# A change to a kernel

A Trainium2 kernel in raw Bass. Each change is traced through the code before it is run; then its result is given, and at the end why.

## The inputs

The reference program's inputs, by name, type and shape:

~~~text
x: float32 [6250, 128]
src: int32 [206250]
dst: int32 [206250]
edge_weight: float32 [206250]
L0_gnn_W: float32 [128, 128]
L0_gnn_W_gate: float32 [128, 1]
L0_gnn_b_gate: float32 [1]
L1_gnn_W: float32 [128, 128]
L1_gnn_b: float32 [128]
L2_gnn_W_msg: float32 [256, 128]
L2_gnn_b_msg: float32 [128]
L2_gnn_W_upd: float32 [256, 128]
L2_gnn_b_upd: float32 [128]
L3_gnn_hyperedge_weight: float32 [6250]
L3_gnn_W: float32 [128, 128]
L3_gnn_b: float32 [128]
L3_gnn_gamma: float32 [128]
L3_gnn_beta: float32 [128]
~~~

## The kernel

This version passes the check below. Parts that the changes do not touch are left out, as marked.

~~~python
from contextlib import ExitStack
import concourse.bass as bass
import numpy as np
from concourse import mybir
from concourse.bass import IndirectOffsetOnAxis
F32, I32, BF16, F16 = mybir.dt.float32, mybir.dt.int32, mybir.dt.bfloat16, mybir.dt.float16
ALU = mybir.AluOpType
ACT = mybir.ActivationFunctionType
AX = mybir.AxisListType
P = 128
NODES, EDGES = 6250, 206250
TILES = -(-NODES // P)
LAST = NODES - (TILES - 1) * P
WD = 2
WCOLS = WD * TILES
GROUPS = 25
WINDOWS = GROUPS * P
HOT = 8
TILE_HOTS = P // WD // HOT
HALF = HOT // 2
PAIRS = HOT // 2
WEIGHTS = 2
HOT_SLOTS = 3
ALIGN = 16
SAMPLES = 102
# ... lines 26 to 35 left out
BATCH = 5
BATCHES = -(-GROUPS // BATCH)
LOT_BANKS = (3, 6, 7)
THREE = -(-TILES // 3)
PARTS = 2 * P + 2
EPS = 1e-5
SLOTS = 6
LAP = 2 * SLOTS
W_UP, H_UP = 256.0, 64.0
W_MAX, W0_MAX = 2.0, 4.0
SET = 7
# ... lines 47 to 52 stand in the diff
    if isinstance(j, int):
        return t[:, j]
    return t[:, bass.ds(j, 1)].rearrange("p a f -> p (a f)")
def slab(t, j):
    if isinstance(j, int):
        return t[j]
    return t[bass.ds(j, 1)].rearrange("a p n -> (a p) n")
def on(j, lag=0):
# ... lines 61 to 68 stand in the diff
    return (c // 2 + 2) % (SLOTS // 2)
def tiles_loop(eng, body, lag):
# ... lines 71 to 78 left out
def batch(m):
    return range(m * BATCH, min(m * BATCH + BATCH, GROUPS))
def hot_at(c, h):
    return (c * TILE_HOTS + h) % HOT_SLOTS
# ... lines 83 to 99 left out
def gnn_kernel(nc, x, src, dst, edge_weight, w0, wg0, bg0, w1, b1, wm, bm, wu, bu, hyper, w3, b3, gamma, beta, out):
    ctx = ExitStack()
    with ctx:
        sems = {}
        def s(name):
            if name not in sems:
                sems[name] = ctx.enter_context(nc.semaphore(name))
            return sems[name]
        place = [16512]
        def at(name, shape, dt, offset):
            size = int(np.prod(shape[1:])) * ESIZE[dt]
            return nc.alloc_sbuf_tensor_at(name, shape, dt, offset=offset), offset + -(-size // 32) * 32
        def keep(name, shape, dt):
            t, place[0] = at(name, shape, dt, place[0])
            return t
        src_pad = nc.dram_tensor("src_pad", (PADDED,), I32).ap()
# ... lines 116 to 121 stand in the diff
        ident = keep("ident", [P, P], F32)
        minus16 = keep("minus16", [P, P], F16)
        w0g = keep("w0g", [P, P + 1], F32)
        w1t = keep("w1t", [P, P], F32)
        w3s = keep("w3s", [P, P], F32)
        w_h = keep("w_h", [P, 2, P], F32)
        w_s = keep("w_s", [P, P], F32)
        b1s = keep("b1s", [P, P], F32)
        bus = keep("bus", [P, P], F32)
# ... lines 131 to 137 stand in the diff
        indeg = keep("indeg", [P, TILES], F32)
        binv = keep("binv", [P, TILES], F32)
        hyp = keep("hyp", [P, TILES], F32)
        t49 = keep("t49", [P, 3, TILES], F32)
        small = keep("small", [P, SLOTS, 8], F32)
# ... lines 143 to 159 stand in the diff
        tab, r = at("tab", [P, SAMPLES, 3, ALIGN], I32, o)
        hot_b, r = at("hot_b", [P, SAMPLES // 2, P, 2], BF16, r)
        hot_g, r = at("hot_g", [P, SAMPLES // 2, GROUPS, 2], BF16, r)
        rec, _ = at("rec", [P, GROUPS, BLOCKS, 3, ALIGN], I32, o)
# ... lines 164 to 168 left out
        before, r = at("before", [P, P], F32, r)
        ones, r = at("ones", [P, P], F32, r)
        diff, r = at("diff", [P, P], I32, r)
        hrows, r = at("hrows", [P, P], F32, r)
# ... lines 173 to 178 stand in the diff
        code, r = at("code", [P, BATCH, P], F32, r)
        w_run, o = at("w_run", [P, RUN], F32, o)
# ... lines 181 to 183 left out
        ri, o = at("ri", [P, 2, BATCH, P], I32, o)
# ... lines 185 to 188 left out
        hist, o = at("hist", [P, GROUPS], F32, o)
        tot, o = at("tot", [P, 3, GROUPS], F32, o)
        bad, o = at("bad", [P, 8], F32, o)
        first, o = at("first", [P, GROUPS], I32, o)
        basei, o = at("basei", [P, GROUPS], I32, o)
        basef, o = at("basef", [P, GROUPS], F32, o)
# ... lines 195 to 229 left out
        ps = ctx.enter_context(nc.psum_tensor("ps", [P, 8, 512], F32))
# ... lines 231 to 234 left out
        def two_tiles(j):
            cols = by_source.rearrange("i p j a d -> p i j (a d)")
            return cols[:, :, j] if isinstance(j, int) else cols[:, :, bass.ds(j, 1)].rearrange("p i j n -> p i (j n)")
# ... lines 238 to 249 left out
        def counts_stored(eng):
            eng.wait_ge(s("stored0"), 16 * 25)
            eng.wait_ge(s("stored1"), 16 * 24)
        @block.sync
        def _(sp):
            def run_in(to, of, over, done, nth):
                tail = P - P // 4
                sp.dma_start(to[0:tail, 0:RUN + over], bass.AP(of.tensor, 0, [[RUN, tail], [1, RUN + over]])).then_inc(s(done), 16)
                sp.wait_ge(s("run_pads"), nth)
                sp.dma_start(to[tail:FILLED, 0:RUN + over], bass.AP(of.tensor, tail * RUN, [[RUN, FILLED - tail], [1, RUN + over]])).then_inc(s(done), 16)
                sp.dma_start(to[FILLED:FILLED + 1, 0:EDGES - FILLED * RUN], vec(of[FILLED * RUN:EDGES])).then_inc(s(done), 16)
# ... lines 261 to 264 left out
            sp.wait_ge(s("x_zero"), 1)
            sp.dma_start(X[0:LAST, TILES - 1, :], x[(TILES - 1) * P:NODES]).then_inc(s("x_in"), 16)
# ... lines 267 to 279 stand in the diff
                sp.wait_ge(s("g_parts"), c + 1)
                tiles = slice(c * SET, (c + 1) * SET)
# ... lines 282 to 296 stand in the diff
                    for a, b in ((1, dst_pad), (0, src_pad), (0, w_pad)):
                        sp.dma_start(vec(b[EDGES:PADDED]), pad_rows[0:1, a, :]).then_inc(s("pad_in"), 16)
                    sp.wait_ge(s("pad_in"), 96)
                    for ph in range(5):
# ... lines 301 to 319 stand in the diff
                            return
                        q = load_at(ph, c) % SLOTS
                        if ph < 4:
                            if later(j, SLOTS):
                                sp.wait_ge(s(f"sum_done{ph}"), j - (SLOTS - 1))
                            elif ph > 1:
                                sp.wait_ge(s(f"sum_done{ph - 1}"), TILES - SLOTS + 1 + c)
                            sp.dma_start(a_tiles[:, q].rearrange("p (i a) d -> p i (a d)", a=2), two_tiles(j)).then_inc(s(f"a_in{q}"), 16)
                        elif c % 2 == 0:
                            if later(j, SLOTS):
# ... lines 330 to 333 left out
                            pair = rows[c // 2] if isinstance(j, int) else rows[bass.ds(k * (SLOTS // 2) + c // 2, 1)].rearrange("i p n -> (i p) n")
                            sp.dma_start_transpose(a_turned[:, pair_at(c)].rearrange("d j a p -> d (j a) p"), pair).then_inc(s(f"turned_in{pair_at(c)}"), 16)
                    tiles_loop(sp, step, 0)
            def general_sum(ph):
                sp.wait_ge(s("g_rows_all"), ph + 1)
                sp.dma_start(h_dram.rearrange("(i p) f -> p i f", p=P), rows_all[:]).then_inc(s("g_table"), 16)
                with sp.Fori(0, CHUNKS) as c:
                    sp.wait_ge(s("g_free"), c + (ph * (CHUNKS + 1) + 1))
                    for a, b in enumerate((src_pad, dst_pad, w_pad)):
                        sp.dma_start(edge_in[:, a:a + 1], b[bass.ds(c * P, P)].rearrange("(a b) -> a b", b=1)).then_inc(s("g_in"), 16)
# ... lines 344 to 351 left out
        def _(pool):
# ... lines 353 to 355 left out
            g.iota(basei[:], pattern=[[-TILES * WD * P, GROUPS]], base=0, channel_multiplier=-TILES * WD).then_inc(s("iotas"), 1)
# ... lines 357 to 365 left out
            for n in range(GROUPS):
                g.indirect_dma_start(out=rec[:, n].rearrange("p k a b -> p (k a b)"), out_offset=None, in_=table,
# ... lines 368 to 376 stand in the diff
            interleave(0)
            interleave(1)
# ... lines 379 to 388 left out
            def layers(general):
                if not general:
                    return
                pool.wait_ge(s("keys_in"), 16 * BATCHES)
# ... lines 393 to 403 left out
        def _(pe):
            mm, tr = nc.tensor.matmul, nc.tensor.transpose
            pe.wait_ge(s("hot_samples"), 1)
            for f in range(SAMPLES):
                last = mm(ps[:, 2, 0:GROUPS], hot_b[:, f // 2, :, f % 2], hot_g[:, f // 2, :, f % 2], start=f == 0, stop=f == SAMPLES - 1)
            last.then_inc(s("hist_ps"), 1)
# ... lines 410 to 417 left out
            mm(ps[:, 3, 32:32 + GROUPS], ones[:], hist[:], start=True, stop=True).then_inc(s("hist_ps"), 1)
# ... lines 419 to 421 left out
            mm(ps[:, 1, 2 * P:3 * P], wraw[:, 6], wraw[:, 3], start=True, stop=True).then_inc(s("w_ps"), 1)
            for j in range(TILES + 1):
# ... lines 424 to 428 left out
                if j >= 1:
                    t, lot = j - 1, (j - 1) // 3
                    pe.wait_ge(s("h0_copied"), t + 1)
                    if lot >= 3 and t % 3 == 0:
                        pe.wait_ge(s("h0_done"), (lot - 2) * 3)
                    mm(ps[:, LOT_BANKS[lot % 3], (t % 3) * (P + 1):(t % 3 + 1) * (P + 1)], hts0[:, t % SLOTS], w0g[:], start=True, stop=True).then_inc(s("h0_mm"), 1)
                if j == 7:
                    pe.wait_ge(s("bad"), 1)
                    mm(ps[:, 0, 0:1], ones[:], bad[:, 7:8], start=True, stop=True).then_inc(s("bad_ps"), 1)
            def general_sum(ph):
                with pe.Fori(0, CHUNKS) as c:
                    with pe.Fori(0, TILES) as j:
# ... lines 441 to 459 stand in the diff
                        pe.wait_ge(s("hi_done"), n - 1)
                        take_high(*before_at(b, c, u))
                    if later(j, 1) or u >= 3:
                        pe.wait_ge(s("lo_done"), n - 2)
                    h, bank = hot_at(c, u // 2), 2 * unit_at(c, u)
                    for v in range(HALF):
                        win = (u % 2) * HALF + v
                        into = lambda k: ps[:, bank + k, 0:HALF * WCOLS].rearrange("p (i x) -> p i x", i=TILES)[:, :, v * WD:(v + 1) * WD]
                        rows_ = hot_r[:, h, win // 2, :, win % 2]
                        codes = lambda a: hot_c[:, h, win // 2, a, :, win % 2].rearrange("p (i d) -> p i d", i=TILES)
                        mm(into(0), rows_, codes(0), start=v == 0, stop=True, skip_group_check=True)
# ... lines 471 to 489 stand in the diff
                    tiles_loop(pe, build, 0)
# ... lines 491 to 499 stand in the diff
                        q = c % SLOTS
                        if on(j) and not general:
# ... lines 502 to 505 left out
                            if later(j, 2):
                                pe.wait_ge(s(f"low_ready{ph}"), j - 1)
                                pe.wait_ge(s(f"agg_ready{ph}"), j - 1)
                            for i in range(TILES):
                                last = mm(ps[:, c % 2, 0:PARTS], a_slot(ph, c, i), moving[:, i], start=i == 0, stop=i == TILES - 1)
                            last.then_inc(s(f"sum_done{ph}"), 1)
                        if ph != 3 and on(j, 1):
                            t, d = j - 1, c - 1
                            pe.wait_ge(s(f"agg_ready{ph}"), t + 1)
                            if later(t, 2):
# ... lines 516 to 520 left out
                        if ph != 3 and on(j, 2):
# ... lines 522 to 526 left out
                            if ph == 1:
                                last = mm(o[:, 0:P], aggt[:, d % SLOTS, 0], w1t[:], start=True, stop=True)
                            elif ph == 2:
                                mm(o[:, 0:P], aggt[:, d % SLOTS, 0], w_s[:], start=True, stop=True)
                                last = mm(o[:, 0:2 * P], aggt[:, d % SLOTS, 1], w_h[:].rearrange("p a f -> p (a f)"), start=False, stop=True, skip_group_check=True)
                            else:
                                last = mm(o[:, 0:P], w3s[:], aggt[:, d % SLOTS, 0], start=True, stop=True)
                            last.then_inc(s(f"mm_done{ph}"), 1)
                    if general:
                        general_sum(ph)
                    else:
                        pe.wait_ge(s(f"h_ready{ph}"), SET if ph == 1 else TILES)
# ... lines 539 to 549 left out
        def _(dve):
# ... lines 551 to 575 left out
            def norm(ph):
                c = Chain(dve, s("norm"), ph * 3)
                half = lambda a: stats[:, :, a]
# ... lines 579 to 592 left out
            for j in range(TILES):
                last = v.bn_stats(stats[:, j], X[:, j])
# ... lines 595 to 610 left out
            v.tensor_scalar(first[:], tot[:, 1], -1.0, 0.0, ALU.add, ALU.max).then_inc(s("first_ready"), 1)
# ... lines 612 to 635 left out
            def edge_keys(m, at_step):
                lot, n = batch(m), len(batch(m))
# ... lines 638 to 643 left out
                if at_step == 1:
                    ch.wait(done["src"])
                    if m:
                        dve.wait_ge(s("keys_in"), 16 * m)
                    v.tensor_copy(pre[:, 0:n, 0], ri[:, 0, 0:n])
                    done["codes"] = ch.mark(v.scalar_tensor_tensor(four(code[:, 0:n]), field(1), float(TILES), four(ri[:, 1, 0:n]), ALU.mult, ALU.add))
                if at_step == 2:
# ... lines 651 to 654 left out
                    done["high"] = ch.mark(v.tensor_scalar(four(pre_w[:, 0]), field(2).bitcast(F32), W_UP, None, ALU.mult))
                if at_step == 3:
                    ch.wait(done["high"])
                    v.scalar_tensor_tensor(four(pre_w[:, 1]), field(2).bitcast(F32), W_UP, four(pre_w[:, 0]), ALU.mult, ALU.subtract)
                    v.tensor_scalar(pre[:, 0:n, 1], code[:, 0:n], -1.0, 255.0, ALU.max, ALU.min).then_inc(s("pre"), 1)
            for j in range(TILES + SET + 3):
# ... lines 661 to 667 left out
                if m in range(BATCHES):
                    edge_keys(m, at_step)
                for c in range(SET):
# ... lines 671 to 678 stand in the diff
                v.tensor_scalar(t49[:, 0], indeg[:], 1.0, None, ALU.max)
                c(v.tensor_scalar(t49[:, 1], indeg[:], 0.0, None, ALU.is_gt))
                c(v.reciprocal(t49[:, 2], t49[:, 0]))
                c(v.tensor_tensor(binv[:], t49[:, 2], t49[:, 1], ALU.mult))
            def general_sum(ph):
                to, of = (0, 1) if ph in (0, 4) else (1, 0)
                v.memset(acc[:], 0.0).then_inc(s("g_free"), 1)
                dve.wait_ge(s("g_free"), ph * (CHUNKS + 1) + 1)
                with dve.Fori(0, CHUNKS) as n:
                    c = Chain(dve, s("g_chain"), (n + ph * CHUNKS) * 2)
                    dve.wait_ge(s("g_in"), (n + (ph * CHUNKS + 1)) * 48)
# ... lines 690 to 693 left out
                    c(v.tensor_copy(keys[:, 0:1], edge_in[:, to:to + 1]))
                    v.tensor_scalar(pick[:], edge_in[:, of:of + 1], float(NODES - 1), None, ALU.min).then_inc(s("g_pick"), 1)
# ... lines 696 to 698 left out
                    with dve.Fori(0, TILES) as j:
                        v.tensor_scalar(one_hot[:], gio[:], keys[:, bass.ds(j + 2, 1)], keys[:, 1:2], ALU.is_equal, ALU.mult).then_inc(s("g_hot"), 1)
# ... lines 701 to 703 left out
            def layers(general):
                def hots(j, k, c, h):
                    b = hot_at(c, h)
# ... lines 707 to 737 stand in the diff
                    dve.wait_ge(s("g_zero"), 1)
                    v.tensor_scalar(rows_all[:, :, 0:P], H0[:], 1.0 / H_UP, None, ALU.mult).then_inc(s("g_rows_all"), 1)
                    general_sum(0)
                    v.tensor_tensor(X[:], X[:], acc[:, :, 0:P], ALU.add).then_inc(s("g_x"), 1)
                    dve.wait_ge(s("g_x"), 1)
# ... lines 743 to 760 stand in the diff
                        v.tensor_copy(to, hbig[:, c % 2]).then_inc(s(f"split_hi{ph}"), 1)
                        dve.wait_ge(s(f"split_hi{ph}"), c + 1)
                        if c >= 2:
                            dve.wait_ge(s(f"h_ready{ph}"), c - 1)
                        v.tensor_tensor(dbig[:, c % 2], hbig[:, c % 2], to, ALU.subtract).then_inc(s(f"split_d{ph}"), 1)
                def next_rows(ph, j, c):
                    at_ = lambda n: (j - n, (c - n) % SLOTS)
                    part = lambda to, t, a, z: to[:, t, a:z] if isinstance(t, int) else to[:, bass.ds(t, 1), a:z].rearrange("p a f -> p (a f)")
                    col = lambda to, t: to[:, t:t + 1] if isinstance(t, int) else to[:, bass.ds(t, 1)]
                    to = Hb if ph == 1 else Ha
                    if on(j, 5):
                        t, z = at_(5)
                        dve.wait_ge(s("new_row"), t + 1 + (ph - 1) * TILES)
                        v.tensor_scalar(part(to, t, 0, P), hnew[:, z, 0], 1.0, None, ALU.mult).then_inc(s("new_high"), 1)
# ... lines 775 to 780 left out
                    if on(j, 5):
                        t, z = at_(5)
                        dve.wait_ge(s("new_high"), t + 1 + (ph - 1) * TILES)
                        v.tensor_tensor(hnew[:, z, 1], hnew[:, z, 0], part(to, t, 0, P), ALU.subtract).then_inc(s("new_rest"), 1)
# ... lines 785 to 787 left out
                    if on(j, 4):
                        t, z = at_(4)
                        v.reciprocal(col(rstd, t), sds[:, z:z + 1]).then_inc(s("row_inv"), 1)
                        dve.wait_ge(s("row_inv"), t + 1 + (ph - 1) * TILES)
                        v.scalar_tensor_tensor(col(nmr, t), mvs[:, z, 0:1], -1.0, col(rstd, t), ALU.mult, ALU.mult).then_inc(s("row_norm"), 1)
                e = Chain(dve, s("g_after")) if general else None
                for ph in (1, 2, 3, 4):
                    if ph == 1 or (general and ph < 4):
# ... lines 796 to 798 left out
                        if general:
                            if ph == 1:
                                v.memset(rows_all[:, :, P:P + 1], 1.0).then_inc(s("g_ones"), 1)
                            dve.wait_ge(s("g_h"), TILES * ph)
# ... lines 803 to 808 stand in the diff
                            c1 = Chain(dve, s("dve_b"))
                            c1(v.tensor_copy(Hb[:, :, 2 * P], hyp[:]))
                            c1(v.tensor_tensor(t49[:, 0], hyp[:], Hb[:, :, 2 * P], ALU.subtract))
                            c1(v.tensor_scalar(Hb[:, :, 2 * P + 1], t49[:, 0], LOW, None, ALU.mult))
                    if general:
# ... lines 814 to 817 left out
                        if ph == 3:
                            v.tensor_copy(rows_all[:, :, P], hyp[:])
                            v.tensor_tensor(rows_all[:, :, 0:P], acc[:, :, 0:P], binv[:].unsqueeze(2).to_broadcast([P, TILES, P]), ALU.mult).then_inc(s("g_rows_all"), 1)
# ... lines 821 to 827 left out
                    def step(j, k, c, ph=ph):
                        q = c % SLOTS
                        if general and on(j):
# ... lines 831 to 833 left out
                            if ph == 4:
                                over = dinv[:, j:j + 1] if isinstance(j, int) else dinv[:, bass.ds(j, 1)]
                                v.tensor_scalar(agg[:, q], mine, over, None, ALU.mult).then_inc(s("agg_ready4"), 1)
                            else:
                                v.tensor_copy(agg[:, q], mine).then_inc(s(f"agg_ready{ph}"), 1)
                        if on(j) and not general:
# ... lines 840 to 856 left out
                            else:
# ... lines 858 to 866 left out
                                v.tensor_scalar(agg[:, q], upd[:, q, 0], m[:, 3:4], m[:, 4:5], ALU.mult, ALU.mult).then_inc(s(f"agg_ready{ph}"), 1)
                        if ph in (1, 2) and on(j, 2):
# ... lines 869 to 871 left out
                            if ph == 1:
                                v.tensor_tensor(row(X, t), row(X, t), o[:, 0:P], ALU.add).then_inc(s("upd_done1"), 1)
                                dve.wait_ge(s("upd_done1"), t + 1)
                                last = v.tensor_tensor(row(X, t), row(X, t), b1s[:], ALU.add)
                            else:
# ... lines 877 to 882 left out
                                last = v.tensor_tensor(row(X, t), row(X, t), bus[:], ALU.add)
# ... lines 884 to 887 left out
                            else:
                                last.then_inc(s("x_new"), 1)
# ... lines 890 to 899 left out
            for n, (a, z) in enumerate(lots):
                last = v.bn_stats(stats[:, n], flat[:, a:z])
# ... lines 902 to 909 left out
            v.tensor_tensor(fin[:, 7:8], cols[:, 3:4], fin[:, 6:7], ALU.subtract).then_inc(s("batch"), 1)
# ... lines 911 to 916 left out
        def _(act):
# ... lines 918 to 925 left out
            for to, of in ((w0g[:, 0:P], w0), (w0g[:, P:P + 1], wg0), (w3s[:], w3), (w_h[:, 0], wu[0:P]),
# ... lines 927 to 930 left out
                act.dma_start(to, of).then_inc(s("weights_in"), 16)
# ... lines 932 to 935 left out
            a.copy(tab[:, :, 0], src_run[:].rearrange("p (n b) -> p n b", b=ALIGN)).then_inc(s("tab_src"), 1)
            std(0)
            act.wait_ge(s("eps"), 1)
            for j in range(TILES + 6):
# ... lines 940 to 943 left out
                if j >= 6:
                    t, lot = j - 6, (j - 6) // 3
                    if t % 3 == 0:
                        act.wait_ge(s("gated"), lot + 1)
                    o = ps[:, LOT_BANKS[lot % 3], (t % 3) * (P + 1):(t % 3 + 1) * (P + 1)]
                    a.activation(H0[:, t], o[:, 0:P], ACT.Copy, scale=gates[:, t:t + 1]).then_inc(s("h0_done"), 1)
                lot, part = divmod(j - 5, 3)
                if lot in range(THREE) and part == 0:
                    n = min(3, TILES - 3 * lot)
                    act.wait_ge(s("h0_mm"), 3 * lot + n)
                    o = ps[:, LOT_BANKS[lot % 3], 0:n * (P + 1)].rearrange("p (t f) -> p t f", t=n)
                    a.activation(gates[:, 3 * lot:3 * lot + n], o[:, :, P], ACT.Sigmoid, bias=cols[:, 4:5]).then_inc(s("gated"), 1)
# ... lines 956 to 962 stand in the diff
                        if later(j, 1) or u >= 2:
                            act.wait_ge(s("low_left"), j * HALVES + (u - 1))
# ... lines 965 to 978 stand in the diff
                        low_parts(0, TILES - 1, u)
                def next_rows(ph, j, c):
# ... lines 981 to 990 left out
                    if on(j, 5):
                        t, z = j - 5, (c - 5) % SLOTS
                        to = Hb if ph == 1 else Ha
                        lo = to[:, t, P:2 * P] if isinstance(t, int) else to[:, bass.ds(t, 1), P:2 * P].rearrange("p a f -> p (a f)")
                        a.activation(lo, hnew[:, z, 1], ACT.Copy, scale=LOW).then_inc(s(f"h_ready{ph + 1}"), 1)
                for ph in (1, 2, 3, 4):
                    if ph == 1 or (general and ph < 4):
                        std(ph)
                        if general:
                            with act.Fori(0, TILES) as i:
                                to = rows_all[:, bass.ds(i, 1), 0:P].rearrange("p a f -> p (a f)")
                                relu_row(to, i).then_inc(s("g_h"), 1)
                    if ph == 1 and not general:
                        if ph == 1:
                            counts_stored(act)
                        for c in range(SET + 1):
                            if c < SET:
                                if c >= 2:
                                    act.wait_ge(s(f"split_d{ph}"), c - 1)
                                for i in range(SET):
                                    last = relu_row(hbig[:, c % 2, i], c * SET + i)
                                last.then_inc(s(f"split_h{ph}"), 1)
                            if c:
                                act.wait_ge(s(f"split_d{ph}"), c)
                                a.activation(Ha[:, (c - 1) * SET:c * SET, P:2 * P], dbig[:, (c - 1) % 2], ACT.Copy, scale=LOW).then_inc(s(f"h_ready{ph}"), 1)
                    def step(j, k, c, ph=ph):
# ... lines 1017 to 1022 left out
                        if on(j) and not general:
# ... lines 1024 to 1028 left out
                            a.activation(low[:, q], ps[:, c % 2, P:2 * P], ACT.Copy, scale=1.0 / LOW).then_inc(s(f"low_ready{ph}"), 1)
                        if ph != 3 and on(j, 1):
# ... lines 1031 to 1035 left out
                            a.copy(aggt[:, d % SLOTS, 0:n].rearrange("p a f -> p (a f)"), ps[:, 4 + d % 2, 0:n * P]).then_inc(s(f"aggt_ready{ph}"), 1)
                        if ph in (1, 2) and not general:
                            next_rows(ph, j, c)
                        if ph == 3 and on(j, 1):
# ... lines 1040 to 1042 left out
                            a.activation(lo, upd[:, d % SLOTS, 1], ACT.Copy, scale=LOW).then_inc(s("h_ready4"), 1)
# ... lines 1044 to 1075 left out
~~~

## The check

Each version is built for the chip and then run in the instruction-level simulator with its race detector on. The run must end, and the outputs must be finite and agree with the reference within bounds. A version can fail by a data race, a semaphore race, a deadlock, NaN or inf, wrong values, a read of memory that it has not written, or a refusal by the build. The simulator fills memory that was never written with NaN and refuses most reads of bytes that still belong to an earlier tile.

## Change 1, to the kernel above

~~~diff
--- before.py
+++ after.py
@@ -47,6 +47,12 @@
 FOURS = -(-TILES // 4)
 HALVES = 2 * TILE_HOTS
 FULL = TILES + TILES % 2
+PARTED = FULL + WEIGHTS * TILES
+FIRST = 6
+HALF_TILES = (range(0, 4 * FIRST), range(4 * FIRST, TILES))
+HOMES = (((0, 1), (2, 3)), ((4, 5), (0, 2)), ((1, 3), (4, 0)), ((5, 2), (1, 4)), ((3, 0), (5, 1)), ((2, 4), (3, 5)))
+KEYS = 2 * P
+GROUP_WORDS = KEYS + WEIGHTS * P
 SET_COLS = HALF * WD
 ESIZE = {F32: 4, I32: 4, BF16: 2, F16: 2}
 def row(t, j):
@@ -61,8 +67,14 @@
     return not isinstance(j, int) or 0 <= j - lag < TILES
 def later(j, n):
     return not isinstance(j, int) or j >= n
-def summed_at(h):
-    return range(2 * h, min(2 * h + 2, FOURS))
+def fours_at(c, h):
+    if c % 2:
+        return range(h - 1, h) if 1 <= h <= FIRST else range(0)
+    return range(FIRST + h, FIRST + h + 1) if FIRST + h < FOURS else range(0)
+def pair_of(k, c):
+    return k * (SLOTS // 2) + c // 2
+def home(c, half):
+    return HOMES[c // 2 % len(HOMES)][c % 2][half]
 def load_at(ph, c):
     return (ph - 1) * TILES + c
 def pair_at(c):
@@ -116,6 +128,7 @@
         dst_pad = nc.dram_tensor("dst_pad", (PADDED,), I32).ap()
         w_pad = nc.dram_tensor("w_pad", (PADDED,), I32).ap()
         table = nc.dram_tensor("edge_table", (ROWS, 3 * ALIGN), I32).ap()
+        groups = nc.dram_tensor("edge_groups", (GROUPS + 1, P, GROUP_WORDS), F16).ap()
         by_source = nc.dram_tensor("counts_by_source", (FULL // 2, P, TILES, 2, P), F16).ap()
         g_dram = nc.dram_tensor("gated_parts", (TILES, P, 2 * P), F16).ap()
         X = keep("X", [P, TILES, P], F32)
@@ -131,7 +144,6 @@
         bmu = keep("bmu", [P, P], F32)
         cols = keep("cols", [P, 8], F32)
         stats = keep("stats", [P, TILES, 6], F32)
-        mv = keep("mv", [P, TILES, 2], F32)
         rstd = keep("rstd", [P, TILES], F32)
         nmr = keep("nmr", [P, TILES], F32)
         extra = keep("extra", [P, TILES, 2], F32)
@@ -143,17 +155,16 @@
         flag = keep("flag", [P, 1], I32)
         fin = keep("fin", [P, 8], F32)
         base0 = place[0]
-        meta, o = at("meta", [P, GROUPS, 2, P // 2, 2], F16, base0)
-        meta_w, o = at("meta_w", [P, WINDOWS // 2, WEIGHTS, 2], F16, o)
+        meta, o = at("meta", [P, 2, GROUP_WORDS], F16, base0)
         iota_r, o = at("iota_r", [P, P, 2], F16, o)
         iota_c, o = at("iota_c", [P, TILES, WD, 2], F16, o)
         base1 = o
         hot_r, o = at("hot_r", [P, HOT_SLOTS, PAIRS, P, 2], F16, o)
         hot_c, o = at("hot_c", [P, HOT_SLOTS, PAIRS, 1 + WEIGHTS, WCOLS, 2], F16, o)
-        stage, o = at("stage", [P, 2, 1 + WEIGHTS, FULL, P], F16, o)
+        stage, o = at("stage", [P, 2, PARTED, P], F16, o)
         wt_at = o
-        wt, o = at("wt", [P, 2, WEIGHTS, TILES, P], F16, o)
-        g_in, o = at("g_in", [P, 2, 2 * P], F16, o)
+        wt, o = at("wt", [P, 6, WEIGHTS, len(HALF_TILES[1]), P], F16, o)
+        g_in, o = at("g_in", [P, 4, 2 * P], F16, o)
         assert o <= nc.sbuf_usable_end, o
         H0, o = at("H0", [P, TILES, P], F32, base1)
         assert o <= base0 + 60 * 1024
@@ -173,6 +184,8 @@
         dst_run, r = at("dst_run", [P, RUN + 1], I32, r)
         assert r <= wt_at, (r, wt_at)
         G, o = at("G", [P, TILES, 2, P], F16, wt_at)
+        keys_b, o = at("keys_b", [P, 2, BATCH, KEYS], F16, o)
+        weights_b, o = at("weights_b", [P, 2, BATCH, WEIGHTS * P], F16, o)
         pre, r = at("pre", [P, BATCH, 2, P], F16, o)
         pre_w, r = at("pre_w", [P, WEIGHTS, BATCH, P], F16, r)
         turned_w, r = at("turned_w", [P, WEIGHTS, BATCH * P], F16, r)
@@ -267,13 +280,21 @@
             sp.wait_ge(s("tab_keys"), 1)
             sp.wait_ge(s("tab_src"), 1)
             sp.dma_start(table.rearrange("(p n) a -> p (n a)", p=P), tab[:].rearrange("p n a b -> p (n a b)")).then_inc(s("table_in"), 16)
+            def store_groups(m):
+                lot = batch(m)
+                sp.wait_ge(s("meta_w"), m + 1)
+                sp.wait_ge(s("keys_in"), 16 * (m + 1))
+                to = groups[lot.start:lot.stop].rearrange("n e x -> e n x")
+                sp.dma_start(to[:, :, 0:KEYS], keys_b[:, m % 2]).then_inc(s("meta_stored"), 16)
+                sp.dma_start(to[:, :, KEYS:], weights_b[:, m % 2]).then_inc(s("meta_stored"), 16)
             def turn_keys(m):
-                lot = batch(m)
                 sp.wait_ge(s("pre"), m + 1)
-                sp.dma_start_transpose(meta[:, lot.start:lot.stop].rearrange("e n a q b -> e (n a) (q b)"),
+                if m >= 2:
+                    sp.wait_ge(s("meta_stored"), 32 * (m - 1))
+                sp.dma_start_transpose(keys_b[:, m % 2].rearrange("e n (a x) -> e (n a) x", a=2),
                                        pre[:].rearrange("q n a e -> q (n a e)")).then_inc(s("keys_in"), 16)
                 if m:
-                    sp.wait_ge(s("meta_w"), m)
+                    store_groups(m - 1)
                 sp.dma_start_transpose(turned_w[:].rearrange("e a (n q) -> e (a n) q", q=P),
                                        pre_w[:].rearrange("q a n e -> q (a n e)")).then_inc(s("weights_turned"), 16)
             def store_gated(c):
@@ -282,15 +303,25 @@
                 sp.dma_start(g_dram[tiles].rearrange("i p n -> p i n"), G[:, tiles].rearrange("p i a f -> p i (a f)")).then_inc(s("g_stored"), 16)
             for m in range(3):
                 turn_keys(m)
+            sp.wait_ge(s("meta_stored"), 32)
+            for n in range(2):
+                sp.dma_start(meta[:, n], groups[n]).then_inc(s(f"meta_in{n}"), 16)
             store_gated(0)
             turn_keys(3)
             store_gated(1)
             store_gated(2)
             turn_keys(4)
-            for c in range(3, SET):
+            for c in range(3, SET - 1):
                 store_gated(c)
+            store_groups(BATCHES - 1)
+            spare = (BATCHES - 1) % 2
+            sp.dma_start(groups[GROUPS, :, 0:KEYS], keys_b[:, spare, 0]).then_inc(s("meta_stored"), 16)
+            sp.dma_start(groups[GROUPS, :, KEYS:], weights_b[:, spare, 0]).then_inc(s("meta_stored"), 16)
+            store_gated(SET - 1)
             def layers(general):
                 if general:
+                    for n in range(2):
+                        sp.wait_ge(s(f"meta_in{n}"), 16)
                     for a, b in ((dst, dst_pad), (src, src_pad), (edge_weight.bitcast(I32), w_pad)):
                         sp.dma_start(b[0:EDGES].rearrange("(a b) -> a b", a=15), a.rearrange("(a b) -> a b", a=15)).then_inc(s("pad_in"), 16)
                     sp.wait_ge(s("pads"), 2)
@@ -301,19 +332,30 @@
                         general_sum(ph)
                     return
                 sp.wait_ge(s("g_stored"), 16 * SET)
+                sp.wait_ge(s("meta_stored"), 32 * (BATCHES + 1))
                 def hand_on(j, k, c):
-                    b = c % 2
-                    if later(j, 2):
-                        sp.wait_ge(s("four_done"), (j - 1) * FOURS)
+                    b, pair = c % 2, pair_of(k, c)
+                    if b:
+                        sp.wait_ge(s("hot_ready"), j * TILE_HOTS + TILE_HOTS)
+                        to = (c // 2 + 2) % 2
+                        of = groups[pair + 2] if isinstance(j, int) else groups[bass.ds(pair + 2, 1)].rearrange("a e x -> (a e) x")
+                        sp.dma_start(meta[:, to], of).then_inc(s(f"meta_in{to}"), 16)
+                    if b and later(j, 2):
+                        sp.wait_ge(s("four_done"), (pair - 1) * FOURS + FIRST)
+                    elif later(j, 4):
+                        sp.wait_ge(s("four_done"), (pair - 1) * FOURS)
                     for a, done in enumerate(("hi_done", "lo_done")):
                         part = slice(a * P, (a + 1) * P)
                         sp.wait_ge(s(done), (j + 1) * HALVES)
-                        sp.dma_start(g_in[:, b, part], slab(g_dram, j)[:, part]).then_inc(s(f"g_loaded{b}"), 16)
-                        sp.dma_start_transpose(wt[:, b, a], stage[:, b, 1 + a, 0:TILES].rearrange("p i d -> p (i d)")).then_inc(s(f"wt_in{b}"), 16)
-                    sp.dma_start(two_tiles(j), stage[:, b, 0].rearrange("p (i a) d -> p i (a d)", a=2)).then_inc(s(f"stored{b}"), 16)
+                        sp.dma_start(g_in[:, c % 4, part], slab(g_dram, j)[:, part]).then_inc(s(f"g_loaded{b}"), 16)
+                        for half, tiles in enumerate(HALF_TILES):
+                            first = FULL + a * TILES + tiles.start
+                            sp.dma_start_transpose(wt[:, home(c, half), a, 0:len(tiles)],
+                                                   stage[:, b, first:first + len(tiles)].rearrange("p i d -> p (i d)")).then_inc(s(f"wt_in{b}"), 16)
+                    sp.dma_start(two_tiles(j), stage[:, b, 0:FULL].rearrange("p (i a) d -> p i (a d)", a=2)).then_inc(s(f"stored{b}"), 16)
                 tiles_loop(sp, hand_on, 0)
                 counts_stored(sp)
-                sp.wait_ge(s("added"), FOURS * TILES)
+                sp.wait_ge(s("added"), FOURS * GROUPS)
                 for ph in (1, 2, 3, 4):
                     def step(j, k, c, ph=ph):
                         if not on(j):
@@ -368,9 +410,12 @@
                                      in_offset=IndirectOffsetOnAxis(ap=first[:, n:n + 1], axis=0)).then_inc(s(f"rec_in{n // BATCH}"), 16)
             def interleave(m):
                 pool.wait_ge(s("weights_turned"), 16 * (m + 1))
-                lot = batch(m)
-                pairs = meta_w[:, lot.start * P // 2:lot.stop * P // 2].rearrange("p q a b -> p a q b")
-                g.tensor_copy(pairs, turned_w[:].rearrange("p a (q b) -> p a q b", b=2)).then_inc(s("meta_w"), 1)
+                if m >= 2:
+                    pool.wait_ge(s("meta_stored"), 32 * (m - 1))
+                to = weights_b[:, m % 2].rearrange("p n (q a b) -> p a n q b", q=P // 2, b=2)
+                for a in range(WEIGHTS):
+                    last = g.tensor_copy(to[:, a], turned_w[:, a].rearrange("p (n q b) -> p n q b", n=BATCH, b=2))
+                last.then_inc(s("meta_w"), 1)
             def high_parts(c):
                 pool.wait_ge(s("h0_done"), (c + 1) * SET)
                 g.tensor_copy(G[:, c * SET:(c + 1) * SET, 0], H0[:, c * SET:(c + 1) * SET]).then_inc(s("g_high"), 1)
@@ -441,19 +486,23 @@
                         pe.wait_ge(s("g_hot"), (c + ph * CHUNKS) * TILES + j + 1)
                         mm(ps[:, 0, 0:WIDE], one_hot[:], picked[:], start=True, stop=True).then_inc(s("g_mm"), 1)
             def layers(general):
-                def sum_four(t, b, g):
-                    n, e = t * FOURS + g, (b + g) % 2
-                    if not (isinstance(t, int) and t * FOURS + g < 2):
-                        pe.wait_ge(s("added"), n - 1)
+                def sum_four(n, cp, g, both=True):
+                    f, e = n * FOURS + g, (cp + g) % 2
+                    if not (isinstance(n, int) and n * FOURS + g < 2):
+                        pe.wait_ge(s("added"), f - 1)
+                    half = int(g >= FIRST)
                     for i in range(4 * g, min(4 * g + 4, TILES)):
                         o = ps[:, 6 + e, (i % 4) * P:(i % 4 + 1) * P]
-                        mm(o, wt[:, b, 0, i], g_in[:, b, 0:P], start=i % 4 == 0, stop=False, skip_group_check=True)
-                        mm(o, wt[:, b, 0, i], g_in[:, b, P:2 * P], start=False, stop=False, skip_group_check=True)
-                        last = mm(o, wt[:, b, 1, i], g_in[:, b, 0:P], start=False, stop=True, skip_group_check=True)
+                        for b in range(1 + both):
+                            c = 2 * cp + b
+                            at_ = wt[:, home(c, half), :, i - HALF_TILES[half].start]
+                            mm(o, at_[:, 0], g_in[:, c % 4, 0:P], start=i % 4 == 0 and b == 0, stop=False, skip_group_check=True)
+                            mm(o, at_[:, 0], g_in[:, c % 4, P:2 * P], start=False, stop=False, skip_group_check=True)
+                            last = mm(o, at_[:, 1], g_in[:, c % 4, 0:P], start=False, stop=True, skip_group_check=True)
                     last.then_inc(s("four_done"), 1)
                 def take_high(b, c, u):
                     o = ps[:, 2 * unit_at(c, u) + 1, 0:HALF * WCOLS].rearrange("p (i x) -> p i x", i=TILES)
-                    mm(o, minus16[:], stage[:, b, 1, 0:TILES, u * SET_COLS:(u + 1) * SET_COLS], start=False, stop=True, skip_group_check=True).then_inc(s("low_left"), 1)
+                    mm(o, minus16[:], stage[:, b, FULL:FULL + TILES, u * SET_COLS:(u + 1) * SET_COLS], start=False, stop=True, skip_group_check=True).then_inc(s("low_left"), 1)
                 def half_windows(j, b, c, u):
                     n = j * HALVES + u
                     if later(j, 1) or u >= 2:
@@ -471,19 +520,22 @@
                         mm(into(1), rows_, codes(1), start=v == 0, stop=False, skip_group_check=True)
                         last = mm(into(1), rows_, codes(2), start=False, stop=True, skip_group_check=True)
                     last.then_inc(s("unit_done"), 1)
-                def sums(t, b, n, h):
-                    if h == 0:
-                        pe.wait_ge(s(f"wt_in{b}"), n * 32)
-                        pe.wait_ge(s(f"g_loaded{b}"), n * 32)
-                    for g in summed_at(h):
-                        sum_four(t, b, g)
+                def loaded(n, b):
+                    pe.wait_ge(s(f"wt_in{b}"), (n + 1) * 64)
+                    pe.wait_ge(s(f"g_loaded{b}"), (n + 1) * 32)
                 def build(j, k, c):
+                    back = 1 + (c % 2 == 0)
+                    n, cp = pair_of(k, c) - back, c // 2 - back
                     for h in range(TILE_HOTS):
                         pe.wait_ge(s("hot_ready"), j * TILE_HOTS + (h + 1))
                         half_windows(j, c % 2, c, 2 * h)
                         half_windows(j, c % 2, c, 2 * h + 1)
-                        if later(j, 2):
-                            sums(j - 2, c % 2, k * (SLOTS // 2) + c // 2, h)
+                        for g in fours_at(c, h):
+                            if not isinstance(n, int) or n >= 0:
+                                if g == 0:
+                                    loaded(n, 0)
+                                    loaded(n, 1)
+                                sum_four(n, cp, g)
                 if general:
                     general_sum(0)
                 else:
@@ -491,9 +543,11 @@
                     for u in (HALVES - 2, HALVES - 1):
                         pe.wait_ge(s("hi_done"), (TILES - 1) * HALVES + u + 1)
                         take_high(0, TILES - 1, u)
-                    for t in (TILES - 2, TILES - 1):
-                        for h in range(TILE_HOTS):
-                            sums(t, t % 2, t // 2 + 1, h)
+                    for n in (GROUPS - 2, GROUPS - 1):
+                        for b in range(1 + (n < GROUPS - 1)):
+                            loaded(n, b)
+                        for g in range(FOURS):
+                            sum_four(n, n, g, n < GROUPS - 1)
                 for ph in (1, 2, 3, 4):
                     moving = Hb if ph % 2 == 0 else Ha
                     def step(j, k, c, ph=ph, moving=moving):
@@ -671,8 +725,6 @@
                     if j == max(30 + 3 * c, SET * c + SET + 8):
                         dve.wait_ge(s("g_high"), c + 1)
                         v.tensor_tensor(G[:, c * SET:(c + 1) * SET, 1], H0[:, c * SET:(c + 1) * SET], G[:, c * SET:(c + 1) * SET, 0], ALU.subtract).then_inc(s("g_parts"), 1)
-            dve.wait_ge(s("keys_in"), 16 * BATCHES)
-            dve.wait_ge(s("meta_w"), BATCHES)
             dve.wait_ge(s("iotas"), 5)
             def degrees(c):
                 c(v.tensor_copy(indeg[:], extra[:, :, 0]))
@@ -707,31 +759,35 @@
                     hot = j * TILE_HOTS + h
                     if not (isinstance(j, int) and j == 0 and h < HOT_SLOTS):
                         dve.wait_ge(s("unit_done"), (hot - HOT_SLOTS + 1) * 2)
-                    pairs = bass.ds(hot * PAIRS, PAIRS)
+                    if c % 2 == 0 and h == 0:
+                        slot = c // 2 % 2
+                        dve.wait_ge(s(f"meta_in{slot}"), k * 24 + (c // 4 + 1) * 16)
+                    group = meta[:, c // 2 % 2]
                     at_pair = c % 2 * (P // 4) + h * PAIRS
-                    group = meta[:, j // 2] if isinstance(j, int) else meta[:, bass.ds(k * (SLOTS // 2) + c // 2, 1)].rearrange("p n a q b -> p (n a) q b")
-                    key = lambda a, n: group[:, a, at_pair:at_pair + PAIRS].unsqueeze(2).to_broadcast([P, PAIRS, n, 2])
+                    lanes = group[:, 0:KEYS].rearrange("p (a q b) -> p a q b", a=2, b=2)
+                    weights = group[:, KEYS:].rearrange("p (q a b) -> p q a b", a=WEIGHTS, b=2)
+                    key = lambda a, n: lanes[:, a, at_pair:at_pair + PAIRS].unsqueeze(2).to_broadcast([P, PAIRS, n, 2])
                     v.tensor_tensor(hot_c[:, b, :, 0], iota_c[:].rearrange("p i d a -> p (i d) a").unsqueeze(1).to_broadcast([P, PAIRS, WCOLS, 2]), key(1, WCOLS), ALU.is_equal).then_inc(s("hot_codes"), 1)
                     v.tensor_tensor(hot_r[:, b], iota_r[:].unsqueeze(1).to_broadcast([P, PAIRS, P, 2]), key(0, P), ALU.is_equal)
                     dve.wait_ge(s("hot_codes"), hot + 1)
                     v.tensor_tensor(hot_c[:, b, :, 1:1 + WEIGHTS], hot_c[:, b, :, 0].unsqueeze(2).to_broadcast([P, PAIRS, WEIGHTS, WCOLS, 2]),
-                                    meta_w[:, pairs].unsqueeze(3).to_broadcast([P, PAIRS, WEIGHTS, WCOLS, 2]), ALU.mult).then_inc(s("hot_ready"), 1)
-                def add_four(t, b, g):
-                    n, e = t * FOURS + g, (b + g) % 2
+                                    weights[:, at_pair:at_pair + PAIRS].unsqueeze(3).to_broadcast([P, PAIRS, WEIGHTS, WCOLS, 2]), ALU.mult).then_inc(s("hot_ready"), 1)
+                def add_four(n, cp, g):
+                    f, e = n * FOURS + g, (cp + g) % 2
                     lo, hi = 4 * g, min(4 * g + 4, TILES)
-                    dve.wait_ge(s("four_done"), n + 1)
-                    if not (isinstance(t, int) and t == 0):
-                        dve.wait_ge(s("added"), n - (FOURS - 1))
+                    dve.wait_ge(s("four_done"), f + 1)
+                    if not (isinstance(n, int) and n == 0):
+                        dve.wait_ge(s("added"), f - (FOURS - 1))
                     xs = X[:, lo:hi].rearrange("p i f -> p (i f)")
                     v.scalar_tensor_tensor(xs, ps[:, 6 + e, 0:(hi - lo) * P], 1.0 / (W_UP * H_UP), xs, ALU.mult, ALU.add).then_inc(s("added"), 1)
                 def build(j, k, c):
-                    b = c % 2
                     for h in range(TILE_HOTS):
                         hots(j, k, c, h)
-                        t, tb, hh = (j - 2, b, h - 2) if h >= 2 else (j - 3, 1 - b, h + TILE_HOTS - 2)
-                        if not isinstance(t, int) or t >= 0:
-                            for g in summed_at(hh):
-                                add_four(t, tb, g)
+                        back = 1 + (c % 2 == 0 or h < 2)
+                        n, cp = pair_of(k, c) - back, c // 2 - back
+                        for g in fours_at(c if h >= 2 else c - 1, (h - 2) % TILE_HOTS):
+                            if not isinstance(n, int) or n >= 0:
+                                add_four(n, cp, g)
                 if general:
                     dve.wait_ge(s("g_iotas"), 1)
                     v.memset(rows_all[:], 0.0).then_inc(s("g_zero"), 1)
@@ -743,18 +799,15 @@
                 else:
                     dve.wait_ge(s("g_parts"), SET)
                     tiles_loop(dve, build, 0)
-                    for h in range(TILE_HOTS - 2, TILE_HOTS):
-                        for g in summed_at(h):
-                            add_four(TILES - 3, 0, g)
-                    for t in (TILES - 2, TILES - 1):
+                    for g in range(FOURS - 1, FOURS):
+                        add_four(GROUPS - 3, GROUPS - 3, g)
+                    for n in (GROUPS - 2, GROUPS - 1):
                         for g in range(FOURS):
-                            add_four(t, t % 2, g)
-                    dve.wait_ge(s("added"), FOURS * TILES)
+                            add_four(n, n, g)
+                    dve.wait_ge(s("added"), FOURS * GROUPS)
                 for j in range(TILES):
                     v.bn_stats(stats[:, j], X[:, j])
                 def split(ph):
-                    if ph == 1:
-                        counts_stored(dve)
                     for c in range(SET):
                         dve.wait_ge(s(f"split_h{ph}"), c + 1)
                         to = Ha[:, c * SET:(c + 1) * SET, 0:P]
@@ -803,6 +856,8 @@
                             dve.wait_ge(s("g_ones"), 1)
                             v.memset(small[:, 0, 6:7], 0.0).then_inc(s("g_rows_all"), 1)
                         else:
+                            counts_stored(dve)
+                            dve.wait_ge(s("meta_in1"), 16 * (GROUPS // 2 + 1))
                             v.memset(Ha[:, :, 2 * P:2 * P + 1], 1.0)
                             v.memset(Ha[:, :, 2 * P + 1:PARTS], 0.0)
                             split(ph)
@@ -956,7 +1011,7 @@
             def layers(general):
                 def low_parts(b, c, u):
                     of = ps[:, 2 * unit_at(c, u) + 1, 0:HALF * WCOLS].rearrange("p (i x) -> p i x", i=TILES)
-                    a.copy(stage[:, b, 2, 0:TILES, u * SET_COLS:(u + 1) * SET_COLS], of).then_inc(s("lo_done"), 1)
+                    a.copy(stage[:, b, FULL + TILES:PARTED, u * SET_COLS:(u + 1) * SET_COLS], of).then_inc(s("lo_done"), 1)
                 def build(j, k, c):
                     b, n = c % 2, k * (SLOTS // 2) + c // 2
                     for u in range(HALVES):
@@ -965,14 +1020,14 @@
                             low_parts(*before_at(b, c, u))
                         if u == 0 and later(j, 2):
                             act.wait_ge(s(f"stored{b}"), n * 16)
-                            act.wait_ge(s(f"wt_in{b}"), n * 32)
+                            act.wait_ge(s(f"wt_in{b}"), n * 64)
                         act.wait_ge(s("unit_done"), j * HALVES + (u + 1))
                         bank = 2 * unit_at(c, u)
                         of = ps[:, bank:bank + 2, 0:HALF * WCOLS].rearrange("p k (i x) -> p k i x", i=TILES)
-                        a.copy(stage[:, b, 0:2, 0:TILES, u * SET_COLS:(u + 1) * SET_COLS], of).then_inc(s("hi_done"), 1)
+                        a.copy(stage[:, b, 0:2 * FULL].rearrange("p (k i) d -> p k i d", k=2)[:, :, 0:TILES, u * SET_COLS:(u + 1) * SET_COLS], of).then_inc(s("hi_done"), 1)
                 if not general:
                     for b in range(2):
-                        a.activation(stage[:, b, 0, TILES], minus16[:], ACT.Copy, scale=0.0)
+                        a.activation(stage[:, b, TILES], minus16[:], ACT.Copy, scale=0.0)
                     tiles_loop(act, build, 0)
                     for u in (HALVES - 2, HALVES - 1):
                         act.wait_ge(s("low_left"), (TILES - 1) * HALVES + u + 1)
~~~

### Trace

1. Hunks in order.
   - Constants: TILES=49, GROUPS=25, FOURS=13, HALVES=16, FULL=50, so PARTED=148, KEYS=256, GROUP_WORDS=512. `HALF_TILES` holds 24 and 25 tiles; `HOMES` maps six pairs to six half slots.
   - Helpers `fours_at`, `pair_of` and `home` replace `summed_at`.
   - DRAM `groups` is [26, P, 512]. `mv` is removed.
   - SBUF: `meta` shrinks to two slots and `meta_w` goes. `stage` is flattened, `wt` gets six homes and `g_in` four slots. `keys_b` and `weights_b` follow G.
   - SP prelude: `store_groups`, `meta_stored`, `meta_in0/1`. SP `hand_on`: meta prefetch, new four_done waits, four transposes per tile.
   - Pool `interleave` becomes two copies.
   - PE: `sum_four` over a pair, `loaded`, new build schedule and tail.
   - DVE: two prelude waits removed, hots read a slot of `meta`, adds go by pair, `counts_stored` moves, a meta_in1 wait is added.
   - ACT: new stage indices, wt_in wait n*64.

2. Space. meta plus meta_w went from 25600 to 2048 bytes. stage went from 76800 to 75776, wt from 50176 to 76800, g_in from 1024 to 2048. With mv (416 padded) gone, the net is +2656 bytes. From base1, H0's assert still has the room it had or more. The scratch limit `r <= wt_at` loses 1024 bytes relative to its start, and some of its members are unseen.

3. Stage indices. The ACT copy views 0:100 as k=2 of 50, so counts go to 0..48 and high weights to 50..98. Low weights use `FULL + TILES:PARTED` = 99..147. Transposes start at 50 and 99, plus 24 for the second half; `take_high` reads 50..98. The zero column is slot 49. All agree.

4. Prelude counts. Does `meta_stored` mix increments? turn_keys(1) issues store 0 (32). turn_keys(2) waits 32 before store 1, turn_keys(3) waits 64 before store 2, turn_keys(4) waits 96 before store 3. Store 4 and the spare row bring 192, and layers wait `32 * (BATCHES + 1)` = 192. Pool's waits 32, 64, 96 follow weights_turned increments issued after SP's same wait, so they are already met. For keys_in, store_groups(m-1) waits 16*m after transpose m is issued, but `pre` m+1 follows DVE's own wait on keys_in 16*m. Ordered.

5. Layout. weights_b is (q a b) and hots reads (q a b); keys_b is (a q b) and hots reads the same. Pool reads and writes SBUF only. The spare row 25 is written, and the prefetch at pair 23 reads it.

6. meta slots. Pair m uses slot m%2. For c=0,2,4,10 at k=0 the waits are 16,16,32,48, matching groups 0; 1; 0,2; 1,3,5. Pair 24, if k=8, c=0, waits 208 = 13 loads. The prefetch of pair m+2 follows `hot_ready` for tile 2m+1, so DVE has both finished with the slot and passed its count. meta_in1 ends at 13*16, which DVE waits for. `tiles_loop` is left out; the k*24 formula needs k in units of six tiles, as `k * (SLOTS // 2)` implies.

7. Sum schedule. PE odd tile 2m+1 does pair m-1, g 0..5 at h 1..6. Even tile 2m does pair m-2, g 6..12 at h 0..6. Tile 3 starts pair 0, tile 48 finishes pair 22, and the tail does 23 and 24. DVE lags two h: at h<2 it takes `c - 1` with back=2, which gives pair m-2 for both parities. After tile 48 only g=12 of pair 22 remains, and `range(FOURS - 1, FOURS)` covers it. Bank parity (cp+g)%2 follows f because laps are of six pairs. In the bank, start is only on the first matmul of i%4==0, b==0; the other columns find bits clear and overwrite, and b=1 accumulates. Correct.

8. Are homes reused too early? t3 takes 0,2 (pair 0's first halves) after four_done 6. t4 takes 1,3 after 13. t5 takes 4,0 after 19, t6 takes 5,2 after 26. t7:1,4; t8:3,0; t9:5,1; t10:2,4; t11:3,5; t12:0,1; t13:2,3; t14:4,5 each replace the halves freed by the same rule. g_in slot c%4 replaces tile j-4 of pair-2, covered by both thresholds. Data slots are safe.

9. Deadlock. SP tile 2m needs four_done (m-1)*13, reached by PE in tile 2m. SP tile 2m+1 needs six more, reached by PE in tile 2m+1 from loads of tiles 2m-2 and 2m-1. ACT tile j waits only for tile j-2's DMAs. PE needs `added` f-1, and DVE supplies the two-back add in time. No cycle.

10. Semaphores of the loads. wt_in0: PE waits (n+1)*64 in tile 2n+3, h=1. SP may by then have issued tile 2n+2's transposes on wt_in0. ACT waited `wt_in{b}` for (n+1)*64 at u=0 of tile 2n+2, before any hi_done of that tile, and SP's issue follows hi_done. The count was complete first; closed.

11. g_loaded0 has no such ACT wait. Its only wait is `pe.wait_ge(s(f"g_loaded{b}"), (n + 1) * 32)` in `loaded`, now at tile 2n+3. Run n=0: tile 0 issues two loads (+16 each) on g_loaded0. Tile 2 issues its first after `hi_done` 48; at j=2, b=0 neither four_done branch applies. PE asks for 32 only in tile 3 after h=1's windows, and nothing makes SP's tile 2 issue come after that wait. So tile 0's one finished load plus tile 2's first load can make 32 while tile 0's other half is still landing.
    - Middle trip: tile 2n+2 waits four_done n*13, which proves only `loaded(n-1)`, not n. Same gap.
    - Odd tiles: 2n+3 waits n*13+6, which follows `loaded(n, 1)`. Closed for g_loaded1.
    - The earlier form waited g_loaded in tile j at h=0, ahead of the units whose hi_done SP needed, so it was ordered.
    - Does queue order save it? The Trainium skill's DMA page says completion is not FIFO per issuing engine, and warns that two DMAs in flight sharing a semaphore let a later one fill an earlier one's count. The stored and wt_in completions of tile 2n say nothing of the g_in load. The suspicion stands.

12. Remaining places. Removing DVE's keys_in and meta_w waits leaves the fast path covered by SP's waits on 192 and g_stored before wt is written. In the general path rows_all may overlie keys_b, and its address is left out. ACT's hbig against the last meta_in1 load also rests on an unseen address.

13. Weighing. Values on a typical schedule should be right, since tile 0's loads finish long before tile 3. The ordering defect on g_loaded0 exists on every trip: four g_in slots are served by two semaphores, and even tiles run one load ahead of the wait. A race detector working by order should report this as a wait that different increments can meet. The doubt is whether it takes same-queue DMAs as ordered. The forecast is a semaphore race, with a pass as the alternative.

Verdict before the run: it fails with a semaphore race (chance of passing: 34 in 100).

### Result

The version passed the check. It also gave the right result on a Trainium2 chip.

## Why change 1 passed

A near version failed with a data race:

~~~text
RaceCondition: Single-core race (core 0)
WRITE(Ha_116) without proper synchronization with prior op READ(stage_77) that updates stored0 to 400, but this WRITE only waited on stored0 >= 384. The prior op is SDMA packets on HWDGE queue of SP (qSPDynamicHW) engines 0,1,2,3,4,5,6,7,8,9,10,11,12,13,14,15 (#409 on engine 0).
[cut]
~~~

From that version to this one:

~~~diff
--- before.py
+++ after.py
@@ -809,6 +809,4 @@
                     v.bn_stats(stats[:, j], X[:, j])
                 def split(ph):
-                    if ph == 1:
-                        counts_stored(dve)
                     for c in range(SET):
                         dve.wait_ge(s(f"split_h{ph}"), c + 1)
@@ -859,4 +857,5 @@
                             v.memset(small[:, 0, 6:7], 0.0).then_inc(s("g_rows_all"), 1)
                         else:
+                            counts_stored(dve)
                             dve.wait_ge(s("meta_in1"), 16 * (GROUPS // 2 + 1))
                             v.memset(Ha[:, :, 2 * P:2 * P + 1], 1.0)
~~~

The easiest break is at the end of the build, where `Ha` takes over bytes that `stage` held. The message proves that overlap, although the address of `Ha` is not printed. `hand_on` last issues the store of tile 48 from `stage`, the 25th on `stored0`, so it ends at 16 * 25 = 400. ACT's wait `act.wait_ge(s(f"stored{b}"), n * 16)` in tile 48 has n = 24, which is 384, exactly the value in the message.

On DVE the near version waited for 400 only inside `split(ph)`, after `v.memset(Ha[:, :, 2 * P:2 * P + 1], 1.0)` and the second memset. The repair puts the wait ahead of these two writes and no others, so one of them is the reported WRITE. Here `counts_stored(dve)` stands before both memsets and covers 400 and 384 for the two stores. The rule comes from the message: here the write must follow a wait for the value that the reading DMA's completion brings, or for that of a later DMA on the same queue and all the same engines.

The old order passed. The likely reason is layout: `meta` plus `meta_w` fell from 25600 to 2048 bytes, so `stage` moved down by 23552 bytes relative to `base0` and may have come to lie under those columns.

The `g_in` loads hold too. ACT's same wait on `stored{b}` orders tile j-2's loads before tile j's, through `hi_done`. The store is issued after them, and both span 128 partitions, so k = 16.

The trace in hindsight. Step 11 went wrong with "The stored and wt_in completions of tile 2n say nothing of the g_in load". It took the page's non-FIFO warning without its condition. That warning concerns a later DMA on fewer engines. The DMA page also says that each engine's semaphore increment is a strongly ordered write, which lands after every earlier write from that engine. The store `sp.dma_start(two_tiles(j), stage[:, b, 0:FULL]...)` follows both loads on SP, and both use all 16 engines. So `stored0` at 16 implies `g_loaded0` at 32 before tile 2's first `hi_done`. Step 10 found the same ACT block for `wt_in`, yet step 11 dismissed its `stored{b}` line. The race claimed is absent from the passing version.

The real risk was listed in step 1 as "`counts_stored` moves" and then never visited. Comparing ACT's last wait in the build, 384, with the final 400, beside the two `Ha` memsets, shows why the move matters. The arithmetic of steps 2, 4 and 6 recounts correctly.

To carry over. When a change moves buffers that later phases overlay, check that the first write of the new owner, small memsets included, follows a wait for the last DMA's full count. Before calling a shared DMA semaphore racy, check whether a later DMA of the same queue, with both on all 16 engines and the later one already waited for, orders the earlier increments.
